# A change to a kernel

A Trainium2 kernel in Tile. Each change is traced through the code before it is run; then its result is given, and at the end why.

## The inputs

From the reference program:

~~~python
kernel_name = 'mk_xattn_ffn_d4_seqx_r4_d018c2'
~~~

The reference program's inputs, by name, type and shape:

~~~text
x: float32 [8, 256, 256]
ctx_1024: float32 [8, 256, 256]
mask_BxS2_bk0: bool [8, 256]
mask_Bx1xSxS2_bf0: bool [8, 1, 256, 256]
L0_xattn_Wk: float32 [256, 256]
L0_xattn_Wq: float32 [256, 256]
L0_xattn_Wv: float32 [256, 256]
L0_xattn_Wo: float32 [256, 256]
L0_ffn_gate_w: float32 [256, 8]
L0_ffn_w1: float32 [8, 256, 1024]
L0_ffn_b1: float32 [8, 1024]
L0_ffn_w2: float32 [8, 1024, 256]
L0_ffn_b2: float32 [8, 256]
L1_xattn_ln_x_w: float32 [256]
L1_xattn_ln_x_b: float32 [256]
L1_xattn_ln_l_w: float32 [256]
L1_xattn_ln_l_b: float32 [256]
L1_xattn_Wq: float32 [256, 512]
L1_xattn_Wkv: float32 [256, 1024]
L1_xattn_q_scale: float32 [64]
L1_xattn_k_scale: float32 [64]
L1_xattn_Wo: float32 [512, 256]
L1_xattn_ln_o_w: float32 [256]
L1_xattn_ln_o_b: float32 [256]
L1_ffn_W_in: float32 [256, 1024]
L1_ffn_b_in: float32 [1024]
L1_ffn_W_out: float32 [1024, 256]
L1_ffn_b_out: float32 [256]
L2_xattn_ln_media_w: float32 [256]
L2_xattn_ln_media_b: float32 [256]
L2_xattn_ln_lat_w: float32 [256]
L2_xattn_ln_lat_b: float32 [256]
L2_xattn_Wq: float32 [256, 512]
L2_xattn_Wk: float32 [256, 512]
L2_xattn_Wv: float32 [256, 512]
L2_xattn_Wout: float32 [512, 256]
L2_ffn_Wg: float32 [256, 8]
L2_ffn_bg: float32 [8]
L2_ffn_W1: float32 [8, 256, 512]
L2_ffn_b1: float32 [8, 512]
L2_ffn_W2: float32 [8, 512, 256]
L2_ffn_b2: float32 [8, 256]
L3_xattn_wq_w: float32 [256, 256]
L3_xattn_wq_b: float32 [256]
L3_xattn_wk_w: float32 [256, 256]
L3_xattn_wk_b: float32 [256]
L3_xattn_wv_w: float32 [256, 256]
L3_xattn_wv_b: float32 [256]
L3_xattn_wo_w: float32 [256, 256]
L3_xattn_wo_b: float32 [256]
L3_xattn_ln_g: float32 [256]
L3_xattn_ln_b: float32 [256]
L3_ffn_w1: float32 [1024, 256]
L3_ffn_b1: float32 [1024]
L3_ffn_w2: float32 [256, 1024]
L3_ffn_b2: float32 [256]
~~~

## The kernel

This version passes the check below. Parts that the changes do not touch are left out, as marked.

~~~python
from contextlib import ExitStack
import numpy as np
import concourse.bass as bass
import concourse.tile as tile
from concourse import mybir
from concourse.masks import make_identity
from concourse._compat import with_exitstack
F32 = mybir.dt.float32
F16 = mybir.dt.float16
BF16 = mybir.dt.bfloat16
I32 = mybir.dt.int32
U8 = mybir.dt.uint8
AF = mybir.ActivationFunctionType
ALU = mybir.AluOpType
AX = mybir.AxisListType
PSUM = bass.MemoryType.PSUM
DRAM = bass.MemoryType.DRAM
P = 128
B = 8
S = 256
D = 256
T = B * S
NT = T // P
LN_EPS = 1e-5
SW = 64.0
MAGIC = 12582912.0
G2 = 1
PRE = 4
def take(g, n):
    for _ in range(n):
        if next(g, g) is g:
            return
def chain(*fs):
    def g(b):
        for f in fs:
            yield from f(b)
    return g
def drain(g):
    for _ in g:
        pass
class Net:
    def __init__(self, tc, aps):
        self.tc = tc
        self.nc = tc.nc
        self.a = aps
        self.n = 0
    def name(self, s):
        self.n += 1
        return f"{s}_{self.n}"
    def pool(self, ctx, name, bufs=1, side=None):
        return ctx.enter_context(
            self.tc.tile_pool(name=name, bufs=bufs, side=side, reuse_waits="tile")
        )
    def t(self, pool, shape, dt, tag, bufs=None):
        kw = {} if bufs is None else {"bufs": bufs}
        return pool.tile(shape, dt, tag=tag, name=self.name(tag), **kw)
    def bank(self, tag):
        return self.t(self.ps, [P, 512], F32, tag, 2)
    def setup(self, ctx):
        nc, tc = self.nc, self.tc
        self.keep = self.pool(ctx, "keep")
        self.dram = ctx.enter_context(tc.tile_pool(name="dram", bufs=1, space=DRAM))
        self.ps = ctx.enter_context(
            tc.tile_pool(name="psum", bufs=1, space=PSUM, reuse_waits="tile")
        )
        self.x = self.t(self.keep, [P, NT, D], F32, "x")
        self.ident = self.t(self.keep, [P, P], F32, "ident")
        make_identity(nc, self.ident)
        self.ones = self.t(self.keep, [P, P], F32, "ones")
        nc.gpsimd.memset(self.ones, 1.0)
        self.cm = self.t(self.keep, [P, B, 2], F32, "cm")
        self.cr = self.t(self.keep, [P, B, 2], F32, "cr")
    def xb(self, b):
        return self.x[:, 2 * b : 2 * b + 2, :]
    def stats(self, pool, src, n, tag="ln", bufs=None):
        nc = self.nc
        st = self.t(pool, [P, n, 6], F32, tag + "_st", bufs)
        mv = self.t(pool, [P, n, 2], F32, tag + "_mv", bufs)
        for i in range(n):
            nc.vector.bn_stats(st[:, i, :], src[:, i, :])
            nc.vector.bn_aggr(mv[:, i, :], st[:, i, :])
        return mv
    def rstd_exp(self, pool, v, n, tag="re"):
        nc = self.nc
        y = self.t(pool, [P, n], F32, tag + "_y")
        u = self.t(pool, [P, n], F32, tag + "_u")
        nc.scalar.activation(u, v, AF.Ln)
        nc.scalar.activation(y, u, AF.Exp, scale=-0.5)
        nc.vector.scalar_tensor_tensor(u, v, -0.5, y, ALU.mult, ALU.mult)
        nc.vector.tensor_tensor(u, u, y, ALU.mult)
        nc.vector.scalar_tensor_tensor(y, u, 1.5, y, ALU.add, ALU.mult)
        return y
    def exp_tables(self):
        ins = self.nc.scalar.preload_act_table_set("natural_log_exp_and_others")
        self.tc.keep_in_program_order(ins)
    def normalize(self, pool, src, n, z, tag="ln"):
        nc = self.nc
        mv = self.stats(pool, src, n, tag)
        v = self.t(pool, [P, n], F32, tag + "_v")
        nc.vector.tensor_scalar_add(v, mv[:, :, 1], LN_EPS)
        r = self.rstd_exp(pool, v, n, tag)
        for i in range(n):
            nc.vector.tensor_scalar(
                z[:, i, :], src[:, i, :], mv[:, i, 0:1], r[:, i : i + 1],
                ALU.subtract, ALU.mult,
            )
    def load_x(self, b):
        self.nc.sync.dma_start(
            self.x[:, 2 * b : 2 * b + 2, :],
            self.a["x"][b].rearrange("(n p) d -> p n d", p=P),
        )
# ... lines 112 to 122 left out
        for _ in range(3):
# ... lines 124 to 127 left out
    def layernorm(self, pool, src, n, affine=None, tag="z", dst=None):
# ... lines 129 to 134 left out
        r = self.rstd(pool, mv[:, :, 1], n)
        z = self.t(pool, [P, n, D], F32, tag) if dst is None else dst
        for i in range(n):
            if affine is None:
# ... lines 139 to 141 left out
                )
            else:
                w, bb = affine
                nc.vector.scalar_tensor_tensor(
# ... lines 146 to 151 left out
    def split(self, pool, z, n, tag="hl", bufs=None):
        nc = self.nc
        hl = self.t(pool, [P, n, 2, D], F16, tag, bufs)
        nc.scalar.copy(hl[:, :, 0, :], z)
        nc.gpsimd.tensor_tensor(hl[:, :, 1, :], z, hl[:, :, 0, :], ALU.subtract)
        return hl
    def split_T(self, pool, z, n, dest, tag="hl", bufs=None):
        hl = self.split(pool, z, n, tag, bufs)
        self.nc.sync.dma_start_transpose(dest, hl.rearrange("p n l d -> p (n l d)"))
    def weight(self, pool, stage, src, dst_h, dst_l, scale=SW, shape=None):
        nc = self.nc
        nc.sync.dma_start(stage, src)
        nc.scalar.activation(dst_h, stage, AF.Copy, scale=scale)
        nc.vector.scalar_tensor_tensor(dst_l, stage, scale, dst_h, ALU.mult, ALU.subtract)
    def weight_T(self, pool, w, dst, scale=SW):
        nc = self.nc
        N, K = w.shape
# ... lines 169 to 171 left out
        hl = self.t(pool, [P, n, 2, K], F16, "whl")
# ... lines 173 to 179 left out
    def proj3(self, ps, lhs, rhs, start=True, stop=True):
        nc = self.nc
        todo = [(c, lh, rh) for c in range(2) for lh, rh in ((0, 0), (0, 1), (1, 0))]
        for i, (c, lh, rh) in enumerate(todo):
            nc.tensor.matmul(
                ps, lhs(lh, c), rhs(rh, c),
                start=start and i == 0, stop=stop and i == len(todo) - 1,
            )
    def l0_attn(self, ctx, after):
        nc = self.nc
        V = nc.vector
        cst = self.pool(ctx, "a0c")
        NH = 8
# ... lines 193 to 234 left out
        def split(ps):
            f = self.t(wk, [P, D], F32, "kqf", bufs=2)
            nc.scalar.activation(f, ps, AF.Copy, scale=1.0 / SW)
            return f
        def front(b):
            u0 = 2 * b
            v = vs[b % 2]
            if b + 1 < B:
                self.load_x(b + 1)
            cn = self.t(wk, [P, 2, D], F32, "cn")
            nc.sync.dma_start(cn, self.a["ctx_1024"][b].rearrange("(n p) d -> p n d", p=P))
            cT = self.t(wk, [P, 2, 2, 2, P], F16, "cT")
            self.split_T(wk, cn, 2, cT.rearrange("p n l c q -> p (n l c) q"), tag="chl")
            z = self.t(wk, [P, 2, D], F32, "z")
            self.normalize(wk, self.xb(b), 2, z)
            zT = self.t(wk, [P, 2, 2, 2, P], F16, "zT")
            self.split_T(wk, z, 2, zT.rearrange("p n l c q -> p (n l c) q"), tag="zhl")
            kn = kns
            qn = [qns[(u0 + g) % 3] for g in range(2)]
            for i in range(2):
                ps = self.bank("A")
                self.proj3(ps, lambda l, c: cT[:, i, l, c, :], lambda l, c: wkv[:, :, l, c, :])
                kf = split(ps[:, 0:D]).rearrange("p (g h d) -> p g h d", g=2, d=16)
                nc.scalar.activation(
                    v[:, i, :, 0:16], ps[:, D : 2 * D].rearrange("p (h d) -> p h d", d=16),
                    AF.Copy, scale=1.0 / SW,
                )
                for g in range(2):
                    k = kn[g][:, i]
                    nc.scalar.copy(k[:, :, 0:16], kf[:, g])
                    nc.gpsimd.tensor_tensor(k[:, :, 16:32], kf[:, g], k[:, :, 0:16], ALU.subtract)
                    V.tensor_copy(k[:, :, 32:64], k[:, :, 0:32])
                yield
            ps = self.bank("A")
            for i in range(2):
                self.proj3(ps[:, i * D : (i + 1) * D], lambda l, c: zT[:, i, l, c, :],
                           lambda l, c: wq[:, :, l, c, :], start=(i == 0), stop=(i == 1))
            for i in range(2):
                qf = split(ps[:, i * D : (i + 1) * D])
                qf = qf.rearrange("p (g h d) -> p g h d", g=2, d=16)
                for g in range(2):
                    q = qn[g][:, i]
                    nc.gpsimd.memset(q[:, :, 64:66], 0.0)
                    nc.scalar.copy(q[:, :, 0:16], qf[:, g])
                    nc.gpsimd.tensor_tensor(q[:, :, 32:48], qf[:, g], q[:, :, 0:16], ALU.subtract)
                    V.tensor_copy(
                        q[:, :, 0:64].rearrange("p h (l r d) -> p r h l d", l=2, r=2)[:, 1],
                        q[:, :, 0:64].rearrange("p h (l r d) -> p r h l d", l=2, r=2)[:, 0],
                    )
            for g in range(2):
                ks = self.t(wk, [P, 2, NH, P], F16, "ks", bufs=4)
                nc.sync.dma_start_transpose(
                    ks.rearrange("p n h q -> p (n h) q"), kn[g].rearrange("p n h c -> p (n h c)")
                )
                qs = self.t(wk, [P, 2, NH, P], F16, "qs", bufs=4)
                nc.sync.dma_start_transpose(
                    qs.rearrange("p n h q -> p (n h) q"), qn[g].rearrange("p n h c -> p (n h c)")
                )
                ops[u0 + g] = [ks, qs, qn[g]]
            yield
        def mid(u):
            ks, qs, qn = ops[u]
            mxs = self.t(wk, [P, 2, NH], F32, "mxs", bufs=2)
            for h in range(NH):
                ps = self.bank("B")
                for i in range(2):
                    nc.tensor.matmul(
                        ps[:, i * S : (i + 1) * S], qs[:, i, h, :], ks[:, :, h, :],
                        start=(i == 0), stop=(i == 1),
                    )
                for i in range(2):
                    junk = self.t(wk, [P, S], BF16, "junk", bufs=2)
                    V.tensor_tensor_reduce(
                        out=junk, in0=ps[:, i * S : (i + 1) * S], in1=mnat[:, i, :],
                        scale=1.0, scalar=-3.0e38, op0=ALU.add, op1=ALU.max,
                        accum_out=mxs[:, i, h : h + 1],
                    )
                yield
            mx = mxs.unsqueeze(3)
            V.tensor_copy(qn[:, :, :, 64:65], mx)
            V.tensor_tensor(qn[:, :, :, 65:66], mx, qn[:, :, :, 64:65], ALU.subtract)
            q2 = self.t(wk, [P, 2, NH, P], F16, "qs", bufs=4)
            nc.sync.dma_start_transpose(
                q2.rearrange("p n h q -> p (n h) q"), qn.rearrange("p n h c -> p (n h c)")
            )
            ops[u] = [ks, q2]
        oTs = {}
        def back(u):
# ... lines 323 to 328 left out
            for g in range(2 * hg, 2 * hg + 2):
                pts = []
                for j in range(4):
# ... lines 332 to 341 left out
                            start=False, stop=(kb == 1),
                        )
                    pt = self.t(wk, [P, 2, S], F32, "pt", bufs=5)
                    nc.scalar.activation(pt, st, AF.Exp, scale=1.0 / 16.0)
                    pts.append(pt)
                    if j % 2:
                        yield
                pv = self.bank("D")
                for kb in range(2):
                    for j in range(4):
                        nc.tensor.matmul(
                            pv[32 * j : 32 * j + 32, 0:S], v[:, kb, 4 * g + j, :],
                            pts[j][:, kb, :],
                            start=(kb == 0), stop=(kb == 1),
                            tile_position=(0, 32 * j),
                        )
                nc.scalar.copy(oT[:, g, :], pv[:, 0:S])
            if hg == 0:
                return
            zo = self.t(wk, [P, 2, D], F32, "zo")
            for i in range(2):
                pt_ = self.bank("D")
                for g in range(4):
                    nc.tensor.transpose(
                        pt_[:, g * P : (g + 1) * P], oT[:, g, i * P : (i + 1) * P], self.ident
                    )
                ov = pt_.rearrange("p (h c) -> p h c", c=32)
                rd = self.t(wk, [P, 16, 1], F32, "rd")
                V.reciprocal(rd, ov[:, :, 16:17])
                V.tensor_tensor(
                    zo[:, i, :].rearrange("p (h d) -> p h d", d=16), ov[:, :, 0:16],
                    rd.to_broadcast([P, 16, 16]), ALU.mult,
                )
            yield
            zoT = self.t(wk, [P, 2, 2, 2, P], F16, "zoT")
            self.split_T(wk, zo, 2, zoT.rearrange("p n l c q -> p (n l c) q"), tag="ohl")
            ps = self.bank("D")
            for i in range(2):
                self.proj3(ps[:, i * D : (i + 1) * D], lambda l, c: zoT[:, i, l, c, :],
                           lambda l, c: wo[:, :, l, c, :], start=(i == 0), stop=(i == 1))
            xb = self.xb(b).rearrange("p n d -> p (n d)")
            V.scalar_tensor_tensor(xb, ps, 1.0 / SW, xb, ALU.mult, ALU.add)
            yield
        drain(front(0))
        drain(mid(0))
        aft = iter(())
        for u in range(2 * B):
            m = mid(u + 1) if u % 2 == 0 else iter(())
            f = front(u // 2 + 1) if u % 2 == 0 and u // 2 + 1 < B else iter(())
            if u % 2:
                m = mid(u + 1) if u + 1 < 2 * B else iter(())
            bk = back(u)
            for _ in range(4):
                take(f, 1)
                take(m, 2)
                take(bk, 1)
                take(aft, 1)
            drain(m)
            drain(f)
            drain(bk)
            if u % 2:
                drain(aft)
                aft = after(u // 2)
        drain(aft)
    def bcast(self, pool, src, tag):
        t = self.t(pool, [P, src.shape[0]], F32, tag)
        self.nc.sync.dma_start(t, src.partition_broadcast(P))
        return t
    def weight_N(self, pool, w, dst, scale=SW):
        K, N = w.shape
        st = self.t(pool, [P, K // P, N], F32, "wns")
        self.weight(
            pool, st, w.rearrange("(c p) n -> p c n", p=P), dst[:, 0], dst[:, 1], scale
        )
    def over_partitions(self, pool, vec, op):
        nc = self.nc
        o = self.t(pool, [P, 1], F32, "ovp")
        if op == "sum":
            ps = self.bank("D")
            nc.tensor.matmul(ps[:, 0:1], self.ones, vec, start=True, stop=True)
            nc.vector.tensor_copy(o, ps[:, 0:1])
            return o
        ps = self.bank("D")
        nc.tensor.transpose(ps[0:1, 0:P], vec, self.ident)
        m = self.t(pool, [1, 1], F32, "ovm")
        nc.vector.reduce_max(m, ps[0:1, 0:P], axis=AX.X)
        ps = self.bank("D")
        nc.tensor.matmul(ps[:, 0:1], self.ones[0:1, :], m, start=True, stop=True)
        nc.vector.tensor_copy(o, ps[:, 0:1])
        return o
    def quot(self, pool, num, den, shape, tag, bufs=None):
        o = self.t(pool, shape, F32, tag, bufs)
        self.nc.vector.reciprocal(o, den)
        self.nc.vector.tensor_scalar_mul(o, o, num)
        return o
    def l1_ffn_weights(self, cst, lp):
        nc, a = self.nc, self.a
        V = nc.vector
        NF = 8
        r = self.r1 = type("R1", (), {})()
        t = lambda shape, dt, tag: self.t(cst, shape, dt, tag)
        r.bin = t([P, NF], F32, "bin")
        nc.sync.dma_start(r.bin, a["L1_ffn_b_in"].rearrange("(c p) -> p c", p=P))
        r.bout = self.bcast(cst, a["L1_ffn_b_out"], "bout")
        r.win = t([P, NF, 2, P], F16, "win")
        r.wout = t([P, NF, D], F16, "wout")
        r.iwin = t([P, NF], F32, "iwin")
        r.iwout = t([P, NF], F32, "iwout")
        r.magic = t([P, 1], F32, "magic")
# ... lines 451 to 453 left out
        def quantise(src, inv, dst):
            am = self.t(lp, [P, 2], F32, "wam", 2)
            V.tensor_reduce(am, src, axis=AX.X, op=ALU.max, apply_absolute_value=True)
            V.tensor_scalar_max(am, am, 1e-8)
            sc = self.quot(lp, 127.0, am, [P, 2], "wsc")
            V.reciprocal(inv, sc)
            q = self.t(lp, [P, 2, D], F32, "wq", 1)
            V.tensor_tensor(q, src, sc.unsqueeze(2).to_broadcast([P, 2, D]), ALU.mult)
            V.tensor_scalar(q, q, MAGIC, MAGIC, ALU.add, ALU.subtract)
            V.tensor_scalar(dst, q, -128.0, 127.0, ALU.max, ALU.min)
# ... lines 464 to 488 left out
    def l1_ffn_z(self, pool, b):
        nc, r = self.nc, self.r1
        self.layernorm(pool, self.xb(b), 2, dst=r.z[b])
        nc.vector.tensor_reduce(
            r.am[:, b : b + 1], r.z[b].rearrange("p n d -> p (n d)"), axis=AX.X, op=ALU.max,
            apply_absolute_value=True,
        )
        for i in range(2):
            xi = self.x[:, 2 * b + i, :]
            nc.gpsimd.tensor_tensor(xi, xi, r.bout, ALU.add)
    def l1_ffn(self, cst, wk, fill1, fill2, after):
        nc, r = self.nc, self.r1
        V = nc.vector
        NF = 8
        def a16(am, tag):
            m = self.t(cst, [P, 1], F32, tag)
            V.reduce_max(m, am, axis=AX.X)
            m = self.over_partitions(cst, m, "max")
            V.tensor_scalar_max(m, m, 1e-8)
            sc = self.quot(cst, 32767.0, m, [P, 1], tag + "s")
            inv = self.t(cst, [P, 1], F32, tag + "i")
            V.reciprocal(inv, sc)
            return sc, inv
# ... lines 512 to 552 left out
        for t in range(4):
            ps = [self.bank("DC"[t % 2]) for _ in range(2)]
            for f in range(NF):
                h = hT[t][:, f, :]
                if f % 2:
                    nc.scalar.activation(h, h, AF.Identity, scale=sh, bias=r.magic)
                else:
                    V.tensor_scalar(h, h, sh, MAGIC, ALU.mult, ALU.add)
                V.tensor_scalar(h, h, MAGIC, r.iwout[:, f : f + 1], ALU.subtract, ALU.mult)
                hq = self.t(wk, [P, 2, 512], F16, "hq", 4)
                nc.scalar.copy(hq[:, 0, :], h)
                e = V if f % 3 == 2 else nc.gpsimd
                e.tensor_tensor(hq[:, 1, :], h, hq[:, 0, :], ALU.subtract)
                for i in range(4):
# ... lines 567 to 573 left out
            for i in range(2):
                xi = self.x[:, 4 * t + 2 * i : 4 * t + 2 * i + 2, :]
                xi = xi.rearrange("p n d -> p (n d)")
                V.scalar_tensor_tensor(xi, ps[i], ih, xi, ALU.mult, ALU.add)
            after(t)
    def l3_setup(self, cst, lp):
        nc, a = self.nc, self.a
        V = nc.vector
        F, NF = 1024, 8
        g = lambda n: a["L3_xattn_" + n]
        r = self.r3 = type("R3", (), {})()
        t = lambda shape, dt, tag: self.t(cst, shape, dt, tag)
        r.wkv = t([P, 4, 2, 2, P], F16, "wkv")
        r.wo = t([P, 2, 2, 2, P], F16, "wo")
# ... lines 588 to 635 left out
        for c in range(0, F, 512):
            bs = self.t(lp, [P, 512], F32, "bs")
            bh = self.t(lp, [P, 512], F16, "bh")
            br = r.brow[:, c : c + 512]
            for q in (0, 32, 64):
                nc.sync.dma_start(
                    bs[q : q + 1],
                    a["L3_ffn_b1"][c : c + 512].rearrange("(o f) -> o f", o=1),
                )
                nc.scalar.activation(bh[q : q + 1], bs[q : q + 1], AF.Copy, scale=SW)
            nc.scalar.copy(br[0:1], bh[0:1])
            nc.scalar.copy(br[32:33], bh[32:33])
            V.scalar_tensor_tensor(br[64:65], bs[64:65], SW, bh[64:65], ALU.mult, ALU.subtract)
        r.means = []
        for nm, n, dst in (("w1", NF, r.w1q), ("w2", 2, r.w2q)):
# ... lines 651 to 666 left out
            sc = self.quot(lp, 1.0, mm, [P, 1], "wsc")
            r.means.append(mm)
            V.tensor_scalar(w, w, sc, MAGIC, ALU.mult, ALU.add)
            V.tensor_scalar(w, w, MAGIC, 1.0, ALU.subtract, ALU.min)
# ... lines 671 to 679 left out
    def l3_pre(self, wk, b):
        nc, a, r = self.nc, self.a, self.r3
        V = nc.vector
# ... lines 683 to 687 left out
        hl = self.split(wk, cn, 2)
# ... lines 689 to 694 left out
        for i in range(2):
            ps = self.bank("A")
            self.proj3(ps, lambda l, c: cT[:, i, l, c, :], lambda l, c: r.wkv[:, :, l, c, :])
            kf = self.t(wk, [P, 2 * D], F32, "kf")
            V.scalar_tensor_tensor(kf, ps, 1.0 / SW, r.bkv, ALU.mult, ALU.add)
# ... lines 700 to 702 left out
        at = self.t(wk, [P, 2, 2, P], F16, "at")
# ... lines 704 to 759 left out
    def l3_stages(self, wk, wk2, out):
        nc, r = self.nc, self.r3
        V = nc.vector
        F, NF = 1024, 8
        keep = {}
        def two(v):
            return v.unsqueeze(1).to_broadcast([P, 2, D])
# ... lines 767 to 813 left out
        def scales(y, amax, n, wk=wk):
            am = self.t(wk, [P, n], F32, "qam", 4)
            V.tensor_tensor(am, amax, y, ALU.mult)
            V.tensor_scalar_max(am, am, 1e-5)
            sc = self.quot(wk, 127.0, am, [P, n], "qsc", 4)
            inv = self.t(wk, [P, n], F32, "qiv", 4)
            V.reciprocal(inv, sc)
            m = self.t(wk, [P, n], F32, "qm", 4)
            V.tensor_tensor(m, y, sc, ALU.mult)
            return m, sc, inv
# ... lines 824 to 920 left out
class Xattn:
    H, DH, I = 8, 64, 512
    def __init__(self, k, pre, l1, aff_c, aff_l, wq, wk, wv, wo, out_aff=None, ahead=2):
        self.k, self.nc, self.pre, self.l1, self.ahead = k, k.nc, pre, l1, ahead
        self.src = aff_c, aff_l, wq, wk, wv, wo, out_aff
        self.cT, self.lT, self.ksc, self.ksl, self.q1, self.vc, self.vl = ({} for _ in range(7))
        self.ks2, self.q2 = {}, {}
    def weights(self, cst, ld):
        k = self.k
        aff_c, aff_l, wq, wk, wv, _, _ = self.src
        self.aff_c = [k.bcast(cst, v, f"ac{i}") for i, v in enumerate(aff_c)]
        self.aff_l = [k.bcast(cst, v, f"al{i}") for i, v in enumerate(aff_l)]
        self.wqt, self.wkt, self.wvt = (
            k.t(cst, [P, 2, 2, self.I], F16, n) for n in ("wqt", "wkt", "wvt")
        )
        for w, d in ((wk, self.wkt), (wv, self.wvt), (wq, self.wqt)):
            k.weight_N(ld, w, d)
    def ctx_pool(self, cp, bufs):
        self.cp, self.cb = cp, bufs
    def prep_pool(self, pp):
        self.pp = pp
    def main_pool(self, mp):
        k, nc, l1, a = self.k, self.nc, self.l1, self.k.a
        V = nc.vector
        H, DH, I = self.H, self.DH, self.I
# ... lines 946 to 963 left out
    def main_loads(self, ld):
        k, nc, a = self.k, self.nc, self.k.a
        V = nc.vector
        H, DH = self.H, self.DH
# ... lines 968 to 986 left out
    def front_pool(self, fp):
        self.fp = fp
    def apply(self, src, mean, r, affine):
        k, V = self.k, self.nc.vector
        z = k.t(self.pp, [P, 2, D], F32, "fz", 2)
        w, bb = affine
        for i in range(2):
            V.scalar_tensor_tensor(
                z[:, i, :], src[:, i, :], mean[:, i : i + 1], w, ALU.subtract, ALU.mult
            )
            V.scalar_tensor_tensor(
                z[:, i, :], z[:, i, :], r[:, i : i + 1], bb, ALU.mult, ALU.add
            )
        return z
    def rstd(self, pool, v, n, dve):
        return self.k.rstd(pool, v, n, eps=None) if dve else self.k.rstd_exp(pool, v, n)
    def stats(self, src, mul, eps, dve):
        k, V = self.k, self.nc.vector
        mv = k.stats(self.pp, src, 2, "fn")
        v = k.t(self.pp, [P, 2], F32, "fn_v")
        V.tensor_scalar(v, mv[:, :, 1], mul, eps, ALU.mult, ALU.add)
        return mv[:, :, 0], self.rstd(self.pp, v, 2, dve)
    def transposed(self, z, tag):
        t = self.k.t(self.pp, [P, 2, 2, 2, P], F16, tag, 2)
        self.k.split_T(self.pp, z, 2, t.rearrange("p n l c q -> p (n l c) q"), tag="zhl")
        return t
    def prep_c(self, b, dve=False):
        k, nc = self.k, self.nc
        cn = k.t(self.pp, [P, 2, D], F32, "fz", 2)
        nc.sync.dma_start(cn, k.a["ctx_1024"][b].rearrange("(n p) d -> p n d", p=P))
        if self.l1:
            m, r = self.stats(cn, 1.0, LN_EPS, dve)
            nc.vector.tensor_copy(k.cm[:, b], m)
            nc.vector.tensor_copy(k.cr[:, b], r)
        else:
            m, r = k.cm[:, b], k.cr[:, b]
        self.cT[b] = self.transposed(self.apply(cn, m, r, self.aff_c), "cT")
    def prep_l(self, b, dve=False):
        k, nc = self.k, self.nc
        m, r = self.stats(k.xb(b), 1.0 + LN_EPS, LN_EPS * LN_EPS, dve)
        z = self.apply(k.xb(b), m, r, self.aff_l)
        self.lT[b] = self.transposed(z, "lT")
    def proj(self, src, w):
        ps = self.k.bank("A")
        self.k.proj3(ps, lambda l, c: src[:, l, c, :], lambda l, c: w[:, l, c, :])
        return ps
    def unit(self, jobs, tag, dve):
        k, nc, fp = self.k, self.nc, self.fp
        V = nc.vector
        H, DH, I = self.H, self.DH, self.I
# ... lines 1037 to 1039 left out
        for i, (src, w, sc, _) in enumerate(jobs):
            ps = self.proj(src, w)
            kf = k.t(fp, [P, I], F32, "kf", bufs=4)
            if sc is None:
                nc.scalar.activation(kf, ps, AF.Copy, scale=1.0 / SW)
            else:
                V.tensor_tensor(kf, ps, sc, ALU.mult)
            sq = k.t(fp, [P, H, DH], F32, "sq", bufs=1)
# ... lines 1048 to 1050 left out
            V.reduce_sum(ss[:, i, :], sq, axis=AX.X)
            kfs.append(kf)
            yield
        ss = ss.rearrange("p n h -> p (n h)")
# ... lines 1055 to 1063 left out
    def key_rows(self, zT, store, b, pool, bufs, tag, dve):
        k, nc = self.k, self.nc
        V = nc.vector
        H, DH = self.H, self.DH
        ks = store[b] = k.t(pool, [P, 2, H, P], F16, tag, bufs)
        kn = k.t(self.fp, [P, 2, H, P], F16, "kn", 2)
        def half(i, o):
            nc.scalar.copy(kn[:, i, :, 0:DH], o)
            nc.gpsimd.tensor_tensor(kn[:, i, :, DH:], o, kn[:, i, :, 0:DH], ALU.subtract)
        if self.l1:
            yield from self.unit(
                [(zT[:, i], self.wkt, None, lambda o, i=i: half(i, o)) for i in range(2)], tag, dve
            )
        else:
            for i in range(2):
                p3 = self.proj(zT[:, i], self.wkt).rearrange("p (h d) -> p h d", d=DH)
# ... lines 1080 to 1087 left out
    def value_rows(self, zT, store, b, pool, bufs, tag):
        k = self.k
        v = store[b] = k.t(pool, [P, 2, self.I], F32, tag, bufs)
        for i in range(2):
            ps = self.proj(zT[:, i], self.wvt)
            self.nc.scalar.activation(v[:, i, :], ps, AF.Copy, scale=1.0 / SW)
            yield
    def ctx_part(self, b, dve=False):
        yield from self.key_rows(self.cT[b], self.ksc, b, self.cp, self.cb, "ksc", dve)
        yield from self.value_rows(self.cT.pop(b), self.vc, b, self.cp, self.cb, "vc")
    def lat_part(self, b, dve=False):
        k, nc = self.k, self.nc
        V = nc.vector
        H, DH = self.H, self.DH
# ... lines 1102 to 1106 left out
        def half(i, o):
            for r in range(2):
                nc.scalar.copy(q1n[:, i, :, r * DH : (r + 1) * DH], o)
            nc.gpsimd.tensor_tensor(q2n[:, i, :, 0:DH], o, q1n[:, i, :, 0:DH], ALU.subtract)
        if self.l1:
            yield from self.unit(
                [(zT[:, i], self.wqt, self.qsc, lambda o, i=i: half(i, o)) for i in range(2)],
                "q", dve,
            )
        else:
            for i in range(2):
                p3 = self.proj(zT[:, i], self.wqt).rearrange("p (h d) -> p h d", d=DH)
# ... lines 1119 to 1130 left out
    def values(self, b):
        nc, DH = self.nc, self.DH
        ks2 = self.ks2[b] = self.ks2s[b % 2]
        nc.sync.dma_start(ks2[0:DH, 0:2], self.ksc[b][0:DH])
        nc.sync.dma_start(ks2[0:DH, 2:4], self.ksl[b][0:DH])
        yield from self.value_rows(self.lT.pop(b), self.vl, b, self.mp, 2, "vl")
    def maxima(self, b):
        k, nc, mp = self.k, self.nc, self.mp
        V = nc.vector
        H, DH, I = self.H, self.DH, self.I
# ... lines 1141 to 1147 left out
        for qb in range(2):
            for h in range(H):
# ... lines 1150 to 1155 left out
                if self.l1:
# ... lines 1157 to 1160 left out
                    )
                else:
                    V.reduce_max(mx[:, qb, h : h + 1], ps, axis=AX.X)
                yield
# ... lines 1165 to 1173 left out
    def attn(self, b):
        k, nc, mp, l1 = self.k, self.nc, self.mp, self.l1
        V = nc.vector
        DH = self.DH
# ... lines 1178 to 1181 left out
        def scores(pr):
            pts = [k.t(mp, [P, 2, 2, S], F32, "pt", bufs=3) for _ in range(2)]
            pt = [pts[kt // 2][:, kt % 2] for kt in range(4)]
            for kt in range(4):
                st = k.bank("C")
                for j in range(2):
# ... lines 1188 to 1195 left out
                    )
                kw = {"bias": self.mcol[:, b, kt : kt + 1]} if l1 and kt < 2 else {}
                nc.scalar.activation(pt[kt].rearrange("p j q -> p (j q)"), st, AF.Exp, **kw)
            ac = [k.t(mp, [P, 2, S], F32, f"ac{i}", bufs=2 - i) for i in range(2)]
# ... lines 1200 to 1250 left out
        if self.out_aff is None:
# ... lines 1252 to 1254 left out
            )
        else:
            o = k.t(mp, [P, 2, D], F32, "oo", bufs=1)
            nc.scalar.activation(o.rearrange("p n d -> p (n d)"), ps, AF.Copy, scale=1.0 / SW)
# ... lines 1259 to 1272 left out
    def start(self, done_c=0, done_l=0, dve=False):
        for b in range(2):
# ... lines 1275 to 1278 left out
            if b not in self.ksc:
                drain(self.ctx_part(b, dve))
            drain(self.lat_part(b, dve))
            if b == 0:
                vals, mx = self.values(0), self.maxima(0)
                for _ in range(4):
                    take(mx, 4)
                    take(vals, 1)
                drain(mx)
        for b in range(2, self.ahead):
            if b not in self.ksc:
                self.prep_c(b, dve)
                drain(self.ctx_part(b, dve))
    def run(self, at, after):
        none = iter(())
        for b in range(B):
            at(b)
            more = lambda n: b + n < B
            steps = [
                (self.maxima(b + 1) if more(1) else none, 4),
                (self.values(b + 1) if more(1) else none, 1),
                (self.attn(b), 1),
            ]
# ... lines 1302 to 1304 left out
            if more(2):
                self.prep_l(b + 2)
            steps.append((self.ctx_part(c) if c < B else none, 1))
            steps.append((self.lat_part(b + 2) if more(2) else none, 1))
            steps.append((after(b - 1) if b else none, 1))
            for _ in range(5):
                for g, n in steps:
                    take(g, n)
            for g, _ in steps:
                drain(g)
        drain(after(B - 1))
class Moe:
    E = 8
    SG = 256.0
    def __init__(self, k, ctx, tmp, pre, F, topk, G, temp, wg, bg, w1, b1, w2, b2):
# ... lines 1320 to 1325 left out
        self.cst = cst = k.pool(ctx, pre + "c")
        t = lambda shape, dt, tag: k.t(cst, shape, dt, tag)
        self.xs = k.t(k.dram, [NSL * P, 2 * D], F16, pre + "xs")
        self.ys = k.t(k.dram, [NSL * P, D], F32, pre + "ys")
        zero = k.t(tmp, [P, 2 * D], F16, "zero")
        nc.gpsimd.memset(zero, 0.0)
        nc.sync.dma_start(
            self.xs.rearrange("(n p) d -> p n d", p=P),
            zero.unsqueeze(1).to_broadcast([P, NSL, 2 * D]),
        )
        self.gw = t([P, 2, 2, E], F16, "gw")
        gst = t([P, 2, E], F32, "gst")
        nc.sync.dma_start(gst, wg.rearrange("(c p) e -> p c e", p=P))
        nc.scalar.activation(self.gw[:, 0], gst, AF.Copy, scale=self.SG)
        nc.vector.scalar_tensor_tensor(
            self.gw[:, 1], gst, self.SG, self.gw[:, 0], ALU.mult, ALU.subtract
        )
        if bg is not None:
            self.bgt = t([P, E], F32, "bgt")
            nc.sync.dma_start(self.bgt, bg.partition_broadcast(P))
        self.one = t([P, P], F16, "one")
        nc.gpsimd.memset(self.one, 1.0)
        self.low = t([P, P], F16, "low")
        nc.gpsimd.affine_select(
            out=self.low, in_=self.one, pattern=[[1, P]], base=0, channel_multiplier=-1,
            compare_op=ALU.is_gt, fill=0.0,
        )
        self.r8 = t([P, E], F32, "r8")
        nc.gpsimd.iota(self.r8, pattern=[[-1, E]], base=E, channel_multiplier=0,
                       allow_small_or_imprecise_dtypes=True)
        self.ios = t([P, NSL], F32, "ios")
        nc.gpsimd.iota(self.ios, pattern=[[1, NSL]], base=0, channel_multiplier=0,
                       allow_small_or_imprecise_dtypes=True)
        self.seg = t([P, E], F32, "seg")
        nc.gpsimd.memset(self.seg, 1.0)
        nc.gpsimd.memset(self.seg[:, 0:1], 0.0)
        self.S = t([P, E], F16, "S")
        self.nb = t([P, E], F32, "nb")
        self.c1 = t([P, E], F32, "c1")
        self.tot = t([P, 1], F32, "tot")
        self.tn = t([P, NSL], F32, "tn")
        for o in (self.S, self.nb, self.c1, self.tot, self.tn):
            nc.gpsimd.memset(o, 0.0)
        self.gates = [t([P, NT], F32, f"gate{i}") for i in range(topk)]
        self.idx = [t([P, NT], I32, f"idx{i}") for i in range(topk)]
        self.ti = t([P, NSL], I32, "ti")
    def route(self, bs, rt, wait):
        k, nc, tc, E, topk = self.k, self.k.nc, self.k.tc, self.E, self.topk
        V = nc.vector
        n = 2 * len(bs)
        t0 = 2 * bs[0]
        t = lambda shape, tag, dt=F32: k.t(rt, shape, dt, tag)
        hls, zTs = [], []
        for b in bs:
            z = t([P, 2, D], "rz")
            k.normalize(rt, k.xb(b), 2, z)
            hl = k.t(rt, [P, 2, 2, D], F16, "hl", 2 * len(bs))
            hls.append(hl)
            zT = k.t(rt, [P, 2, 2, 2, P], F16, "rzT", len(bs))
            nc.scalar.copy(hl[:, :, 0, :], z)
            nc.gpsimd.tensor_tensor(hl[:, :, 1, :], z, hl[:, :, 0, :], ALU.subtract)
            nc.sync.dma_start_transpose(
                zT.rearrange("p n l c q -> p (n l c) q"), hl.rearrange("p n l d -> p (n l d)")
            )
            zTs.append(zT)
        for _ in range(wait):
            yield
        ps = k.bank("A")[:, 0 : n * E].rearrange("p (i e) -> p i e", e=E)
        for i in range(n):
            k.proj3(ps[:, i, :], lambda l, c: zTs[i // 2][:, i % 2, l, c, :],
                    lambda l, c: self.gw[:, l, c, :])
        lg = t([P, n, E], "lg")
        V.tensor_copy(lg, ps)
        yield
        bc = lambda v: v.to_broadcast([P, n, E])
        m = t([P, n, 1], "m")
        p = t([P, n, E], "p")
        if self.bg is None:
            V.reduce_max(m, lg, axis=AX.X)
            V.tensor_tensor(p, lg, bc(m), ALU.subtract)
            nc.scalar.activation(p, p, AF.Exp, scale=1.0 / (self.SG * self.temp))
        else:
            V.scalar_tensor_tensor(
                p, lg, 1.0 / self.SG, self.bgt.unsqueeze(1).to_broadcast([P, n, E]),
                ALU.mult, ALU.add,
            )
            V.reduce_max(m, p, axis=AX.X)
            V.tensor_tensor(p, p, bc(m), ALU.subtract)
            nc.scalar.activation(p, p, AF.Exp, scale=1.0 / self.temp)
        V.reduce_sum(m, p, axis=AX.X)
        V.reciprocal(m, m)
        V.tensor_tensor(p, p, bc(m), ALU.mult)
        r8 = self.r8.unsqueeze(1).to_broadcast([P, n, E])
        ohs, vals = [], []
        for j in range(topk):
            pm = t([P, n, 1], f"pm{j}")
            V.reduce_max(pm, p, axis=AX.X)
            e = t([P, n, E], "e")
# ... lines 1424 to 1427 left out
            V.tensor_tensor(oh, r8, bc(m), ALU.is_equal)
            ohs.append(oh)
            vals.append(pm[:, :, 0])
            if j + 1 < topk:
                V.scalar_tensor_tensor(p, oh, -2.0, p, ALU.mult, ALU.add)
        oh16 = t([P, n, E], "oh16", F16)
        if topk == 1:
            V.tensor_copy(oh16, ohs[0])
            V.tensor_copy(self.gates[0][:, t0 : t0 + n], vals[0])
        else:
            V.tensor_tensor(oh16, ohs[0], ohs[1], ALU.add)
            sm = t([P, n], "sm")
# ... lines 1440 to 1477 left out
        V.tensor_tensor(dd, dd, self.c1, ALU.subtract)
        be = lambda v: v.unsqueeze(1).to_broadcast([P, n, E])
        nb128 = t([P, E], "nb128")
        V.tensor_scalar_mul(nb128, self.nb, 128.0)
# ... lines 1482 to 1517 left out
        if t0 + n == NT:
            V.tensor_copy(self.ti, self.tn)
            V.tensor_single_scalar(self.ti, self.ti, 7, op=ALU.bitwise_and)
        else:
            V.tensor_copy(self.tot, cend[:, E - 1 : E])
            V.tensor_single_scalar(new, new, 0.0, op=ALU.is_gt)
# ... lines 1524 to 1529 left out
    def biases(self, cst, ld):
# ... lines 1531 to 1541 left out
        for nm, src, w in (("b1t", self.b1, self.F), ("b2t", self.b2, D)):
            o = k.t(cst, [P, w], F16, nm)
            nc.gpsimd.memset(o, 0.0)
            for c in range(0, w, 512):
# ... lines 1546 to 1556 left out
                )
            bt.append(o)
        self.b1t, self.b2t = bt
    def load_w1(self, c, dst, ld):
        k, F = self.k, self.F
        self.w1t[c] = dst
        for e in range(self.E):
            for f in range(0, F, 512):
                st = k.t(ld, [P, 512], F32, "ws", 2)
                k.weight(ld, st, self.w1[e, c * P : (c + 1) * P, f : f + 512],
                         dst[:, e, 0, f : f + 512], dst[:, e, 1, f : f + 512])
    def load_w2(self, dst, ld):
        k = self.k
        self.w2t = dst
        for e in range(self.E):
            for c in range(0, self.NC, 2):
                st = k.t(ld, [P, 2, D], F32, "ws2", 5)
                k.weight(
                    ld, st, self.w2[e, c * P : (c + 2) * P, :].rearrange("(c p) d -> p c d", p=P),
                    dst[:, e, c : c + 2, 0, :], dst[:, e, c : c + 2, 1, :],
                )
    def experts(self, wk):
        k, nc, F, NC = self.k, self.k.nc, self.F, self.NC
        V = nc.vector
        w1t, w2t, sel = self.w1t, self.w2t, self.sel
        NHB = F // 512
        terms = [(c, lh, rh) for c in range(2) for lh, rh in ((0, 0), (0, 1), (1, 0))]
        for j in range(self.NSL):
# ... lines 1585 to 1622 left out
            yt = k.t(wk, [P, D], F32, "yt", 2)
            m0 = nc.scalar.activation(yt, yp[:, 0:D], AF.Copy, scale=1.0 / SW)
            m1 = V.scalar_tensor_tensor(
                yt, yp[:, D : 2 * D], 1.0 / SW, yt, ALU.mult, ALU.add
            )
            m2 = nc.sync.dma_start(self.ys[j * P : (j + 1) * P, :], yt)
            self.marks = [m0.ins, m1.ins, m2.ins, m3.ins]
            yield
    def run(self, wk, cb, jobs, more=()):
        todo = list(more)
        tiles = self.experts(wk)
        b = 0
        for j in range(self.NSL):
            take(tiles, 1)
            with ExitStack() as c:
                for ins in self.marks:
                    c.enter_context(self.k.tc.issue_after(ins))
                for g in todo:
                    take(g, 1)
                while b < B and self.pages(b) <= j + 1:
                    todo.append(chain(lambda b: self.combine(cb, b), jobs)(b))
                    b += 1
        for _ in range(20):
            for g in todo:
                take(g, 1)
    def pages(self, b):
        rows = (b // self.G + 1) * self.G * S * self.topk
        return min(self.NSL, (rows + self.E * (P - 1)) // P)
    def combine(self, wk, b):
        k, nc = self.k, self.k.nc
        rows = self.pages(b) * P
        todo = [(i, j) for i in range(2 * b, 2 * b + 2) for j in range(self.topk)]
        got = []
        yield
        for i, j in todo:
            yg = k.t(wk, [P, D], F32, "yg", len(todo))
            nc.gpsimd.indirect_dma_start(
                out=yg,
                out_offset=None,
                in_=self.ys[0:rows, :],
                in_offset=bass.IndirectOffsetOnAxis(ap=self.idx[j][:, i : i + 1], axis=0),
                bounds_check=rows - 1,
                oob_is_err=False,
            )
            got.append(yg)
        yield
        for (i, j), yg in zip(todo, got):
            nc.vector.scalar_tensor_tensor(
                k.x[:, i, :], yg, self.gates[j][:, i : i + 1], k.x[:, i, :],
                ALU.mult, ALU.add,
            )
        yield
STAGES = 8
R = "right"
@with_exitstack
def net(ctx: ExitStack, tc: tile.TileContext, aps, out):
    nc = tc.nc
    k = Net(tc, aps)
    k.setup(ctx)
    g1 = lambda n: aps["L1_xattn_" + n]
    g2 = lambda n: aps["L2_xattn_" + n]
    none = iter(())
    def finish(*stacks):
        for b in range(B):
            nc.sync.dma_start(out[b].rearrange("(n p) d -> p n d", p=P), k.xb(b))
        for s in stacks:
            s.close()
    c0, r0 = ExitStack(), ExitStack()
    if STAGES >= 2:
        rt = k.pool(r0, "m0r", side=R)
        m0 = Moe(k, c0, rt, "m0", 1024, 1, 1, 1.0, aps["L0_ffn_gate_w"], None, aps["L0_ffn_w1"],
                 aps["L0_ffn_b1"], aps["L0_ffn_w2"], aps["L0_ffn_b2"])
        w1t = [k.t(m0.cst, [P, 8, 2, 1024], F16, f"w1t{c}") for c in range(2)]
        ld = k.pool(r0, "m0l", side=R)
    with ExitStack() as c:
        k.l0_attn(c, (lambda b: m0.route([b], rt, 5)) if STAGES >= 2 else lambda b: none)
    if STAGES < 2:
        return finish(r0, c0)
    for c in range(2):
        m0.load_w1(c, w1t[c], ld)
    w2 = k.pool(c0, "m0w")
    m0.biases(w2, ld)
    w2t = k.t(w2, [P, 8, 8, 2, D], F16, "w2t")
    m0.load_w2(w2t, k.pool(r0, "m0g", side=R))
    r0.close()
    wk = k.pool(c0, "m0f")
    r1 = ExitStack()
    if STAGES >= 3:
        x1 = Xattn(k, "x1", True, [g1("ln_x_w"), g1("ln_x_b")], [g1("ln_l_w"), g1("ln_l_b")],
                   g1("Wq"), g1("Wkv")[:, 0:512], g1("Wkv")[:, 512:1024], g1("Wo"),
                   [g1("ln_o_w"), g1("ln_o_b")])
        x1c = k.pool(r1, "x1c", side=R)
        with ExitStack() as c:
            x1.weights(x1c, k.pool(c, "x1l", 2, side=R))
        x1.prep_pool(k.pool(r1, "x1p", side=R))
        for b in range(2):
            x1.prep_c(b, True)
    def early(b):
        if STAGES >= 3 and b < 2:
            x1.prep_l(b, True)
        yield
    m0.run(wk, wk, early)
    c0.close()
    if STAGES < 3:
        return finish(r1)
    f1 = ExitStack()
    mp = k.pool(r1, "x1m", side=R)
    x1.main_pool(mp)
    with ExitStack() as c:
        x1.main_loads(k.pool(c, "x1n"))
    x1.ctx_pool(mp, 3)
    front = ExitStack()
    x1.front_pool(k.pool(front, "x1f", side=R))
    x1.start(2, 2, True)
    k.exp_tables()
    zp = []
    def at(b):
        if b == 6:
            front.close()
            if STAGES >= 4:
                f1c = k.pool(f1, "f1c")
                with ExitStack() as c:
                    k.l1_ffn_weights(f1c, k.pool(c, "f1l"))
                zp.append(k.pool(f1, "f1z", 2))
    def after(b):
        if STAGES >= 4 and b >= 5:
            for q in range(6) if b == 5 else [b]:
                k.l1_ffn_z(zp[0], q)
                yield
    x1.run(at, after)
    r1.close()
    if STAGES < 4:
        return finish(f1)
    r2 = ExitStack()
# ... lines 1757 to 1765 left out
    x2.front_pool(k.pool(pre, "x2g", side=R))
    def fill(bs):
        for b in bs:
            x2.prep_c(b)
            drain(x2.ctx_part(b))
    def tables(t):
        if t == 0:
            k.exp_tables()
    k.l1_ffn(k.pool(f1, "f1h"), k.pool(f1, "f1w", 2), lambda: fill([0]), lambda: fill([1, 2]), tables)
    pre.close()
    f1.close()
    if STAGES < 5:
        return finish(r2)
    c2 = ExitStack()
    if STAGES >= 6:
        rt = k.pool(r2, "m2r", side=R)
        m2 = Moe(k, c2, rt, "m2", 512, 2, G2, 5.0, aps["L2_ffn_Wg"], aps["L2_ffn_bg"],
                 aps["L2_ffn_W1"], aps["L2_ffn_b1"], aps["L2_ffn_W2"], aps["L2_ffn_b2"])
    mp = k.pool(r2, "x2m", side=R)
# ... lines 1785 to 1792 left out
    def at(b):
        if b == 7:
            front.close()
            if STAGES >= 7:
                mw["w"] = [k.pool(c2, f"m2w{c}") for c in range(1)]
                mw["w1"] = [k.t(mw["w"][0], [P, 8, 2, 512], F16, "w1t0")]
                with ExitStack() as c:
                    m2.load_w1(0, mw["w1"][0], k.pool(c, "m2l"))
    def after(b):
        if STAGES >= 6 and b % G2 == G2 - 1:
            yield from m2.route(list(range(b - G2 + 1, b + 1)), rt, 3)
    x2.run(at, after)
    r2.close()
    if STAGES < 6:
        return finish(c2)
    r3 = ExitStack()
    ww = k.pool(c2, "m2x")
    if STAGES < 7:
        w = k.t(ww, [P, 8, 2, 512], F16, "w1t0")
        with ExitStack() as c:
# ... lines 1813 to 1821 left out
    stages = None
    if STAGES >= 7:
        l3c = k.pool(r3, "l3c", side=R)
        with ExitStack() as c:
            k.l3_setup(l3c, k.pool(c, "l3l", side=R))
        s3p = k.pool(r3, "l3s", 2, side=R)
        late = []
        head, stages = k.l3_stages(s3p, late, out)
        pre = ExitStack()
        pw = k.pool(pre, "l3p", side=R)
        more = []
        for b in range(PRE):
            drain(k.l3_pre(pw, b))
        def rest():
            for b in range(PRE, B):
                yield from k.l3_pre(pw, b)
        more.append(rest())
    else:
        head, more = (lambda b: none), []
    m2.run(wk, wk, head, more)
    drain(more[0]) if more else None
    if stages is None:
        c2.close()
# ... lines 1845 to 1847 left out
    c3 = ExitStack()
    late.append(k.pool(c3, "l3w", 2))
    for t in range(B + 2):
        for n in (2, 1, 0):
# ... lines 1852 to 1855 left out
def build(nc, inputs):
    arrays, aps = {}, {}
    for name, v in inputs.items():
        a = np.ascontiguousarray(v)
        arrays[f"in_{name}"] = a
        aps[name] = nc.dram_tensor(
            f"in_{name}", a.shape, mybir.dt.from_np(a.dtype), kind="ExternalInput"
        ).ap()
    out = nc.dram_tensor("out_0_dram", (B, S, D), F32, kind="ExternalOutput").ap()
    with tile.TileContext(nc, schedule_with_timeline_sim=True) as tc:
        net(tc, aps, out)
    return arrays
def kernel(**inputs):
    import concourse.bacc as bacc
    from concourse.bass_utils import run_bass_kernel_spmd
    nc = bacc.Bacc("TRN2", target_bir_lowering=False, num_devices=1)
    arrays = build(nc, inputs)
    r = run_bass_kernel_spmd(nc, [arrays], core_ids=[0])
    return r.results[0]["out_0_dram"]
~~~

## The check

Each version is built for the chip and then run in the instruction-level simulator with its race detector on. The run must end, and the outputs must be finite and agree with the reference within bounds. A version can fail by a data race, a semaphore race, a deadlock, NaN or inf, wrong values, a read of memory that it has not written, or a refusal by the build. The simulator fills memory that was never written with NaN and refuses most reads of bytes that still belong to an earlier tile. Tile gives a tile its slot at its first write; tiles of one tag take their slots in the order in which the code first writes them, while other ready work may be reordered; a deadlock over slots is found when the kernel is built. The race detector takes semaphore waits and drains, with what follows from them, as order. Queue order serves between TensorE's matmuls and transposes, except in the row-tile case below; on another engine it does not order a compute instruction's write after an earlier compute instruction's read, whatever the distance. It also counts as data races, when nothing orders them, two engines on one PSUM bank and 32-partition quadrant, reads included; two matmuls from different row tiles of one tiling mode into one bank and quadrant; and two Pool instructions in which different Q7 cores both read or both write the same 16 partitions, the cores being counted from each operand's start partition. A wait on an engine's compute instruction covers its earlier compute instructions. Most reads of SBUF or PSUM bytes last written under another tensor's name are refused, padding included.

## Change 1, to the kernel above

~~~diff
--- before.py
+++ after.py
@@ -26,6 +26,7 @@
 MAGIC = 12582912.0
 G2 = 1
 PRE = 4
+WAIT = 11
 def take(g, n):
     for _ in range(n):
         if next(g, g) is g:
@@ -384,7 +385,7 @@
             yield
         drain(front(0))
         drain(mid(0))
-        aft = iter(())
+        aft = []
         for u in range(2 * B):
             m = mid(u + 1) if u % 2 == 0 else iter(())
             f = front(u // 2 + 1) if u % 2 == 0 and u // 2 + 1 < B else iter(())
@@ -395,14 +396,15 @@
                 take(f, 1)
                 take(m, 2)
                 take(bk, 1)
-                take(aft, 1)
+                for g in aft:
+                    take(g, 1)
             drain(m)
             drain(f)
             drain(bk)
             if u % 2:
-                drain(aft)
-                aft = after(u // 2)
-        drain(aft)
+                aft.append(after(u // 2))
+        for g in aft:
+            drain(g)
     def bcast(self, pool, src, tag):
         t = self.t(pool, [P, src.shape[0]], F32, tag)
         self.nc.sync.dma_start(t, src.partition_broadcast(P))
@@ -1695,7 +1697,7 @@
         w1t = [k.t(m0.cst, [P, 8, 2, 1024], F16, f"w1t{c}") for c in range(2)]
         ld = k.pool(r0, "m0l", side=R)
     with ExitStack() as c:
-        k.l0_attn(c, (lambda b: m0.route([b], rt, 5)) if STAGES >= 2 else lambda b: none)
+        k.l0_attn(c, (lambda b: m0.route([b], rt, WAIT if b < B - 2 else 0)) if STAGES >= 2 else lambda b: none)
     if STAGES < 2:
         return finish(r0, c0)
     for c in range(2):
~~~

### Trace

**Step 1. The hunks.**
- Hunk 1 adds the constant `WAIT = 11`.
- Hunk 2 turns `aft` from an empty iterator into a list.
- Hunk 3 advances every generator in `aft` once per trip, removes `drain(aft)` at odd u, appends `after(u // 2)` and drains the list at the end. It alters the issue order of the `route` bodies. These touch pool `rt` (tags `rz`, `ln_*`, `hl`, `rzT`, `lg`, `m`, `p` and others), PSUM tag `A`, and the state tiles `S`, `nb`, `c1`, `tot`, `tn`, `gates`, `idx`, `ti`.
- Hunk 4 sets `wait` to 11 for b = 0..5 and to 0 for b = 6, 7. It was 5 for all.

**Step 2. Slot counts.** `rt = k.pool(r0, "m0r", side=R)` has bufs=1. With `len(bs)` = 1, `hl` has 2 slots and `rzT` has 1 slot: `k.t(rt, [P, 2, 2, 2, P], F16, "rzT", len(bs))`. Tag `A` has 2 banks. No tile shape or count changes, so no space sum is needed.

**Step 3. What each `next` on a route does.**
- Next 1 runs normalize, writes `hl`, and writes `zT` by `dma_start_transpose`, then stops at the first wait yield.
- Nexts 2 to `wait` do nothing.
- Next `wait`+1 takes `k.bank("A")`, issues the `proj3` matmuls that read `zTs`, and issues `V.tensor_copy(lg, ps)`.
- Later nexts run the softmax and the state updates. Lines 1440 to 1529 are partly not printed, so the number of yields there is not known.

With wait = 11, `zT` is written at next 1 and read at next 12. With wait = 0 both happen at next 1.

**Step 4. The old schedule.** route(b) is created at the end of u = 2b+1. It gets 4 takes in u = 2b+2 and 4 in u = 2b+3, and is then drained before route(b+1) exists. The read of `zT(b)` comes at next 6, always ahead of the write of `zT(b+1)`. One slot was enough there.

**Step 5. The new schedule, by hand.** Each u gives 4 takes to each generator, in list order.
- route(0) is appended at the end of u=1. It gets nexts 1-4 in u=2, 5-8 in u=3 and 9-12 in u=4. Its matmuls are issued in u=4, trip 3.
- route(1) is appended at the end of u=3. Its next 1 falls in u=4, trip 0, so `zT(1)` is written three trips before `zT(0)` is read.
- A middle case: route(3) writes in u=8, trip 0, and route(2) reads in u=8, trip 3.
- route(5) starts in u=12 and reads in u=14, trip 3. route(6) starts in u=14, trip 0, and both writes and reads there. route(7) runs in the final drain.

So two `rzT` tiles are live at once in program order, on a tag with one slot.

**Step 6. Is that alone a cycle?** The write of `zT(1)` needs the release of `zT(0)`, which needs the matmuls of route(0). Tile may move other ready work ahead of a blocked write. The question is therefore whether those matmuls depend on `zT(1)`. They need `zT(0)`, `gw` and an `A` bank, and `A` tiles are first written in code order.

The `A` tiles in u=4 come from front(3): `ps` for i=0 at trip 0, i=1 at trip 1, the q bank at trip 2, and then the bank of route(0) at trip 3. The inputs of front(3) are `cT` and `zT` of pool `wk`, written at trip 0 from `x` and `ctx_1024`. None of them comes from `rt`. Each of these banks is released by ScalarE copies into `kqf` and `v`, which depend on earlier front and back work only. The bank of route(0) is thus obtained, its matmuls run, and `zT(1)` is then written. No cycle appears for b = 0, and the same holds for the pairs up to (4, 5), where both routes have wait 11 and take their banks in order of b.

**Step 7. The pair (5, 6), where the waits differ.** In u=14, `u // 2 + 1` = 8 is not below B, so there is no front. The first `A` tiles of the two routes, in program order, are:
- trip 0: route(6) next 1 writes `zT(6)`, takes bank A6, issues matmuls reading `zT(6)`, and writes `lg(6)`;
- trip 3: route(5) next 12 takes bank A5, issues matmuls reading `zT(5)`, and writes `lg(5)`.

List order puts route(5) ahead of route(6) within a trip, but at trip 0 route(5) is only at next 9, an idle yield.

The chain is as follows:
- The first write of A5 must follow the first write of A6, since both carry tag `A` and the code writes A6 first.
- The first write of A6 is a matmul that reads `zT(6)`.
- `zT(6)` needs the single `rzT` slot, which is held by `zT(5)`, first written in the code at u=12, trip 0.
- `zT(5)` is released only after the matmuls into A5.

This gives A5 → A6 → `zT(6)` → release of `zT(5)` → A5. The second `A` bank does not break the chain, because the order of first writes within the tag is what holds A5 back. This is a cycle over slots, and it is found when the kernel is built.

**Step 8. Checking the count.** route(5) is appended at `u % 2` with `u // 2` = 5, so at u=11. Nexts 1-4 fall in u=12, 5-8 in u=13 and 9-12 in u=14. The loop `for _ in range(wait): yield` yields 11 times, at nexts 1 to 11, and the bank is taken at next 12. For route(6), `b < B - 2` is 6 < 6, which is false, so wait is 0. It is appended at u=13 and first advanced in u=14, trip 0. The positions in step 7 stand. No unprinted line lies between the start of `route` and `V.tensor_copy(lg, ps)`.

**Step 9. Remaining places.**
- `hl` has 2 slots and is presumably used again after the gate stage, in lines that are not printed. The tail of route(0) starts at next 13 in u=5, before route(2) writes `hl` in u=6. Whether it ends in time depends on yields that cannot be counted here.
- State order: the tail of route(6) starts at next 2 (u=14, trip 1), while the tail of route(5) starts at next 13 (u=15, trip 0). `tn` would be updated in the order 4, 6, 5, 7, and `tot` in the order 4, 6, 5. `pages(5)` bounds the rows as if batches were placed in order. This could give wrong values, but only in a run.
- Reads of `k.xb(b)` by normalize still follow the update in `back(2b+1)`, since the append comes after `drain(bk)`.
- Races: the printed accesses of `route` go through tiles that Tile tracks, and no explicit semaphore is added or removed. No new operand or instruction appears.

**Step 10. Weighing.** The slot cycle of step 7 follows from printed lines alone and holds on every schedule. It is met at build time, ahead of any effect of the reordered state updates, which are only possible faults. The forecast could fail only if A5 were allowed its first write before A6, and the stated rule on tag order excludes that. The expected result is a deadlock on `rzT` and `A` between route(5) and route(6), reported by the build.

Verdict before the run: it deadlocks (chance of passing: 8 in 100).

### Result

The version deadlocked.

~~~text
DeadlockException: Deadlock detected!
Tile rzT_1110_3875 (needed by I-3878, InstDmaTransposeAnt from kernel.py::1389) is waiting for a slot of tag 'rzT' of pool 'm0r' (bufs=1); all of that tag's slots are held by rzT_973_3398.
Tile hl_1222_4289 (needed by I-4291, InstTensorCopy from kernel.py::1387) is waiting for a slot of tag 'hl' of pool 'm0r' (bufs=2); all of that tag's slots are held by hl_1109_3874, hl_972_3397.
Tile wns_1329_4701 (needed by I-4702, InstDMACopy from kernel.py::164) is waiting for a slot of tag 'wns' of pool 'x1l' (bufs=2); all of that tag's slots are held by wns_1327_4693, wns_1328_4697.
If the tiles on a line above must be live at the same time, raise bufs= for their tag or give some of them another tag.
  line 1874, in kernel: arrays = build(nc, inputs)
  line 1867, in build: with tile.TileContext(nc, schedule_with_timeline_sim=True) as tc:
~~~

## Trying a fix

Step 7 found it: rzT_1110 is the transpose target of route(6), and rzT_973, of route(5), holds the only rzT slot; hl_1222, likely of route(7), queues behind. The repair must put route(5)'s bank before route(6)'s, so route(6) also needs WAIT.

~~~diff
--- before.py
+++ after.py
@@ -1698,5 +1698,5 @@
         ld = k.pool(r0, "m0l", side=R)
     with ExitStack() as c:
-        k.l0_attn(c, (lambda b: m0.route([b], rt, WAIT if b < B - 2 else 0)) if STAGES >= 2 else lambda b: none)
+        k.l0_attn(c, (lambda b: m0.route([b], rt, WAIT if b < B - 1 else 0)) if STAGES >= 2 else lambda b: none)
     if STAGES < 2:
         return finish(r0, c0)
~~~

route(5) takes its bank in u=14, trip 3; route(6) takes its own in the final drain, after route(5) is drained, and route(7) starts after that. Banks and, at this end, state updates then go in order of b, so one rzT slot serves. The earlier pairs keep their spacing and the message names none of them. The risk left is the unprinted tail: many yields there could mix the counts of neighbouring routes, and only the run would show it. Chance of passing: 85 in 100.

The patched version passed the check.

The run confirms that the one changed wait removes the deadlock and that the outputs agree with the reference. It did not exercise a chip. The patch removes the cycle: routes 0 to 6 share one delay and `route(7)` runs last. It gives up the zero wait of `route(6)`, whose matmuls move from u=14 to the final drain. The message does not print which routes own the named tiles, but the patch alters the wait of `route(6)` alone, and the deadlock is gone. The word "must" before the patch was too strong: a second `rzT` slot would also break the cycle of step 7, since `zT(6)` would not wait for `zT(5)`. That repair was not run, and it would leave the tail of `route(6)` ahead of that of `route(5)`.

## Why change 1 failed

The deciding rule is Tile's, as the check states it: tiles of one tag are first written in the order in which the code writes them. A free second bank therefore does not let a later reader pass an earlier one.

Before the change, `drain(aft)` at odd u ended each route before the next was created, so one `rzT` slot was enough and the banks went in order of b.

On a chip. The build stops while the instructions are being ordered, so no program exists and nothing reaches a chip.

The trace in hindsight. The forecast before the run was right, and the recount of step 8 stands. One clause of step 6 is false: the copies into `kqf` depend on earlier `mid` work too, since a `kqf` slot is freed by the writes into `qn`, which wait for the transpose of that `qn` in an earlier `mid`. That work does not touch `rt`, so the step's conclusion stands.

Step 9 rested on left-out lines twice: the later use of `hl` was a guess, and the update order "4, 6, 5, 7" depends on unprinted yields. Its effect on values was not run. The patched version lacks that possible second fault, since routes 0 to 6 share one delay and `route(7)` drains last.

To carry over. When a change staggers generators with unequal delays, list for each pool tag the code order of first writes and last reads, above all at the boundary where the delay changes. When all slots of a tag are held, and every reader that would free one of them needs a tile of another tag that is ordered behind the next user of such a slot, the cycle closes. With one slot, a single overlap is enough for the first of these two conditions.
